# A change to a kernel

A Trainium2 kernel in raw Bass. Each change is traced through the code before it is run; then its result is given, and at the end why.

## The inputs

From the reference program:

~~~python
kernel_name = 'mk_xattn_seq_d2_seqx_r4_f3f353'
~~~

The reference program's inputs, by name, type and shape:

~~~text
x: float32 [8, 100, 512]
ctx_2048: float32 [8, 361, 512]
L0_xattn_w_q: float32 [512, 512]
L0_xattn_w_k: float32 [512, 512]
L0_xattn_w_v: float32 [512, 512]
L0_xattn_w_o: float32 [512, 512]
L0_xattn_alpha: float32 []
L1_xattn_ln1_scale: float32 [512]
L1_xattn_ln1_offset: float32 [512]
L1_xattn_wq1: float32 [512, 2048]
L1_xattn_bq1: float32 [2048]
L1_xattn_wk1: float32 [512, 2048]
L1_xattn_bk1: float32 [2048]
L1_xattn_wv1: float32 [512, 2048]
L1_xattn_bv1: float32 [2048]
L1_xattn_wo1: float32 [2048, 512]
L1_xattn_bo1: float32 [512]
L1_xattn_bias_k1: float32 [1, 1, 16, 128]
L1_xattn_bias_v1: float32 [1, 1, 16, 128]
L1_xattn_ln2_scale: float32 [512]
L1_xattn_ln2_offset: float32 [512]
L1_xattn_wq2: float32 [512, 2048]
L1_xattn_bq2: float32 [2048]
L1_xattn_wk2: float32 [512, 2048]
L1_xattn_bk2: float32 [2048]
L1_xattn_wv2: float32 [512, 2048]
L1_xattn_bv2: float32 [2048]
L1_xattn_wo2: float32 [2048, 512]
L1_xattn_bo2: float32 [512]
L1_xattn_bias_k2: float32 [1, 1, 16, 128]
L1_xattn_bias_v2: float32 [1, 1, 16, 128]
L1_xattn_ln_mlp_scale: float32 [512]
L1_xattn_ln_mlp_offset: float32 [512]
L1_xattn_w_fc1: float32 [512, 2048]
L1_xattn_b_fc1: float32 [2048]
L1_xattn_w_fc2: float32 [2048, 512]
L1_xattn_b_fc2: float32 [512]
~~~

## The kernel

This version passes the check below. Parts that the changes do not touch are left out, as marked.

~~~python
from contextlib import ExitStack
import numpy as np
import concourse.bass as bass
from concourse import mybir
F32 = mybir.dt.float32
F32R = mybir.dt.float32r
ACT = mybir.ActivationFunctionType
ALU = mybir.AluOpType
AX_X = mybir.AxisListType.X
P = 128
B, L, D = 8, 100, 512
S = 361
T = S + 1
H = 16
DC = D // P
HALVES = 2
TURNS = HALVES
NB = B // HALVES
# ... lines 19 to 22 left out
LAYERS = 2
FB = 16
# ... lines 25 to 32 left out
BLOCKS = [(j * BLK, min(BLK, H * L - j * BLK)) for j in range(-(-H * L // BLK))]
UNITS = [(0, 1), (2, 3), (4, 5), (6, 7), (8, 9), (10, 11, 12)]
WIDE = 350
PT_STEP = BLK + 1
STEPS = [(k, b) for k in range(len(UNITS)) for b in range(NB)]
LATE = (2, 4)
ASIDE = (7, 12, 15)
PIECES = {
    "start": "q0 q1 k0 q2 k1 k2",
    (0, 0, "a"): "q3", (0, 1, "a"): "k3", (0, 1, "b"): "q4", (0, 2, "a"): "k4",
    (1, 1, "a"): "v0", (1, 1, "b"): "v1", (1, 2, "a"): "q5 o0", (1, 2, "b"): "q6 k5", (1, 3, "a"): "o1 k6",
    (2, 0, "b"): "q7 v2 v3 o2 k7 v4", (2, 1, "a"): "o3", (2, 1, "m"): "q8", (2, 1, "b"): "o4",
    (2, 2, "a"): "k8", (2, 2, "b"): "q9", (2, 3, "a"): "k9",
    (3, 1, "a"): "v5", (3, 1, "b"): "v6", (3, 2, "a"): "q10 o5", (3, 2, "b"): "q11 k10", (3, 3, "a"): "o6 k11",
    (4, 0, "b"): "q12 v7 v8 o7 k12 v9", (4, 1, "a"): "o8", (4, 1, "m"): "q13", (4, 1, "b"): "o9",
    (4, 2, "a"): "k13", (4, 2, "b"): "q14", (4, 3, "a"): "k14",
    (5, 0, "b"): "q15 v10 o10 k15",
    "end": "v11 v12 v13 o11 v14 o12 v15 o13 o14 o15",
}
PLACES = ["start"] + [(k, b, place) for k, b in STEPS for place in "amb"] + ["end"]
KINDS = "qkvo"
def pieces(place):
    return [(word[0], int(word[1:])) for word in PIECES.get(place, "").split()]
ORDER = [piece for place in PLACES for piece in pieces(place)]
W_AT = {piece: i for i, piece in enumerate(ORDER)}
OUTPUTS = {"q": 1, "k": DC, "v": 1, "o": DC}
R_AT = {piece: sum(OUTPUTS[kind] for kind, _ in ORDER[:i]) for i, piece in enumerate(ORDER)}
R_LAYER = sum(OUTPUTS[kind] for kind, _ in ORDER)
W_LAYER = len(ORDER)
# ... lines 62 to 67 stand in the diff
T_AT = {at: i for i, at in enumerate(TURNED)}
S_AT = {at: i for i, at in enumerate(SCORED)}
S_LAYER = len(S_AT)
PARTS = [2 if len(unit) == 2 else DC for unit in UNITS]
U_AT = {(k, b): sum(PARTS[kk] for kk, _ in STEPS[:i]) for i, (k, b) in enumerate(STEPS)}
U_LAYER = sum(PARTS[k] for k, _ in STEPS)
UNIT_OF = [next(k for k, unit in enumerate(UNITS) if sum(BLOCKS[unit[-1]]) >= (h + 1) * L) for h in range(H)]
def build(nc, xT_d, ctxT_d, ctx_d, l0w_d, alpha_d, head_w_d, cols_d, rows_d, norm_d, mlp_w_d, mlp_b_d, out_d):
    s0_d = nc.dram_tensor("s0_scratch", (H * N,), F32).ap()
    diff_d = nc.dram_tensor("diff_scratch", (LAYERS * H, P), F32).ap()
    dv_d = nc.dram_tensor("dv_scratch", (2, LAYERS * H * P), F32).ap()
    with ExitStack() as ctx:
        def sb(name, shape, dt=F32, stack=ctx):
            return stack.enter_context(nc.sbuf_tensor(name, shape, dt))
        def split(name, shape, stack=ctx):
            return sb(name + "_hi", shape, F32R, stack), sb(name + "_lo", shape, F32R, stack)
        def sem(name):
            return ctx.enter_context(nc.semaphore(name))
        ident = sb("ident", [P, P])
        mean_w = sb("mean_w", [P, P])
        zero_col = sb("zero_col", [P, 1])
        eps_col = sb("eps_col", [P, 1])
        alpha_col = sb("alpha_col", [P, 1])
        flag = sb("flag", [P, 1])
        unused = sb("unused", [P, 1])
        stats = sb("stats", [P, 2, 4])
        norm_p = sb("norm_p", [P, DC, 3])
        cols = sb("cols", [P, 4, LAYERS * H])
        mlp_b = sb("mlp_b", [P, FB])
        k_dot = sb("k_dot", [P, LAYERS * H])
        s0_bias = sb("s0_bias", [H, LAYERS])
        w0_hi, w0_lo = split("w0", [P, DC, LAYERS * H])
# ... lines 100 to 103 left out
        r_hi = sb("ctx_rows_hi", [P, NB * 3, D], F32R)
# ... lines 105 to 108 left out
        r_lo = sb("ctx_rows_lo", [P, NB * 3, D], F32R)
# ... lines 110 to 113 left out
        with ExitStack() as single:
# ... lines 115 to 117 left out
            with ExitStack() as batches:
# ... lines 119 to 123 left out
                w0 = sb("w0", [P, DC, LAYERS * H], F32, batches)
# ... lines 125 to 127 left out
            rows_both = sb("rows_both", [LAYERS * H, 2, 2, P], F32, single)
            diff = sb("diff", [LAYERS * H, 2, P], F32, single)
            dv_hi, dv_lo = split("dv", [LAYERS * H, P], single)
# ... lines 131 to 142 left out
        with ExitStack() as layer_start:
            s0_rows = sb("s0_rows", [H, N], F32, layer_start)
# ... lines 145 to 159 left out
        alpha_ld, cols_ld, mlp_b_ld = sems("alpha_ld cols_ld mlp_b_ld")
# ... lines 161 to 170 left out
        rows_ld, diff_s, diff_out, kw_s, kw_sum, w0_hi_s, w0_s, kdot_s, kdot_done, b0_mm, b0_s = sems(
            "rows_ld diff_s diff_out kw_s kw_sum w0_hi_s w0_s kdot_s kdot_done b0_mm b0_s")
# ... lines 173 to 209 left out
            f0, f1 = BLOCKS[UNITS[k][0]][0], sum(BLOCKS[UNITS[k][-1]])
            turn = min(f1, (f0 // RING + 1) * RING)
            return [(0, turn - f0, ring(f0, turn - f0))] + [(turn - f0, f1 - f0, ring(turn, f1 - turn))] * (f1 > turn)
        def pt_columns(k, x):
            f0, rows = BLOCKS[UNITS[k][x]]
            start = f0 - BLOCKS[UNITS[k][0]][0]
            return slice(start, start + rows)
        def x_is(half, blocks):
            return half * (LAYERS + 1) + (blocks + 1)
        def later_out(j, turn, m):
            n = (0, DC, 2 * DC)[j + turn] + m
            return n, bank[1 + n % 3][:, 0:N]
        def norm_at(half, l):
            return half * 6 + l * 2
        block = ctx.enter_context(nc.Block())
        @block.sync
        def _(sp):
            def load_ctx_columns(use, b):
                sp.dma_start(c_in[:, :, b * T:(b + 1) * T], ctxT_d[use % TURNS * NB + b]).then_inc(ct_ld[b], 16)
            def load_ctx_rows(use, b):
                rows = ctx_d[use % TURNS * NB + b].rearrange("(t p) d -> p t d", p=CH)
                sp.dma_start(r_in[0:CH, 3 * b:3 * b + 3, :], rows).then_inc(cr_ld[b], 16)
            def load_stage(use, src):
                sp.dma_start(stage[use % STAGES][:, :], src).then_inc(stage_ld[use % STAGES], 16)
            def load_key_weights(i):
                wait(sp, kw_s, i - KEYS + 1)
# ... lines 236 to 260 stand in the diff
                sp.wait_ge(ls_mm, b + 1)
                load_ctx_columns(1, b)
                sp.wait_ge(lu_mm, b + 1)
                load_ctx_rows(1, b)
                load_key_weights(8 + b)
            for i in range(12, 18):
                load_key_weights(i)
            sp.wait_ge(lr_done, 2 * DC)
            sp.dma_start(out_d[1], xT[:, :, :]).then_inc(landed, 16)
            for i in range(18, LAYERS * H):
                load_key_weights(i)
            def load_weights(ph, i):
                kind, h = ORDER[i]
                wait(sp, stage_free, ph * W_LAYER + i - STAGES + 1)
                load_stage(ph * W_LAYER + i, head_w_d[((ph % LAYERS) * H + h) * 4 + KINDS.index(kind)])
            def load_bias_rows(ph, pair):
                if pair >= 2:
                    sp.wait_ge(y_mm, ph * R_LAYER + R_AT["v", 2 * pair - 3] + 1)
                elif ph > 0:
                    sp.wait_ge(y_mm, ph * R_LAYER)
                else:
                    sp.wait_ge(rows_clear, 2)
                    sp.wait_ge(dv_out, 32)
                at = ((ph % LAYERS) * H + 2 * pair) * P
                for row, part in ((0, 0), (32, 0), (64, 1)):
                    sp.dma_start(dv3[row:row + 1, pair % 2, :].bitcast(F32), dv_d[part:part + 1, at:at + 2 * P])\
                      .then_inc(dv_ld[pair % 2], 16)
            def load_norm(half, l):
                sp.wait_ge(x_ready, x_is(half, l))
                sp.dma_start(norm_p[:, :, :], norm_d[l]).then_inc(norm_ld, 16)
            for half in range(HALVES):
                for l in range(LAYERS):
                    ph = half * LAYERS + l
                    early = WBUFS + STAGES
                    if l == 0:
                        for i in range(early):
                            load_weights(ph, i)
                    load_norm(half, l)
                    sp.wait_ge(s0_row, ph + 1)
                    wait(sp, s_col, ph * S_LAYER)
                    sp.dma_start(s0_d.rearrange("(h n) -> h n", n=N), s0_rows[:, :]).then_inc(s0_out, 16)
                    sp.wait_ge(s0_out, ph * 16 + 16)
                    whole = len(BLOCKS) - 1
                    rows0 = s0_d[0:whole * BLK * NB].rearrange("(j p b) -> p j b", p=BLK, b=NB)
                    rows1 = s0_d[whole * BLK * NB:H * N].rearrange("(p b) -> p b", b=NB)
                    sp.dma_start(s0_cols[0:112, 0:whole, :], rows0[0:112]).then_inc(s0_ld, 16)
                    sp.dma_start(s0_cols[112:BLK, 0:whole, :], rows0[112:BLK]).then_inc(s0_ld, 16)
                    sp.dma_start(s0_cols[0:BLOCKS[whole][1], whole, :], rows1).then_inc(s0_ld, 16)
                    for i in range(early, W_LAYER):
                        load_weights(ph, i)
                        if ORDER[i][0] == "v" and ORDER[i][1] % 2 == 0:
                            load_bias_rows(ph, ORDER[i][1] // 2)
                    if l + 1 < LAYERS:
                        for i in range(early):
                            load_weights(ph + 1, i)
                sp.wait_ge(x_ready, x_is(half, LAYERS))
                sp.dma_start(norm_p[:, :, :], norm_d[LAYERS]).then_inc(norm_ld, 16)
                for fb in range(FB):
# ... lines 319 to 328 stand in the diff
                    sp.dma_start(out_d[half, :, m, :], y_out[:, m, :]).then_inc(landed, 16)
            sp.wait_ge(landed, (HALVES * DC + 1) * 16)
        @block.gpsimd
        def _(pool):
            def copy(out, in_):
                return nc.gpsimd.tensor_tensor(out, in_, zero_col[0:in_.shape[0], :].broadcast_to(tuple(in_.shape)), ALU.add)
            nc.gpsimd.memset(zero_col[:, :], 0.0).then_inc(const0, 1)
            nc.gpsimd.memset(ident[:, :], 0.0).then_inc(const0, 1)
            pool.wait_ge(const0, 2)
            nc.gpsimd.affine_select(out=ident[:, :], in_=ident[:, :], compare_op=ALU.not_equal, fill=1.0, base=0,
                                    pattern=[[-1, P]], channel_multiplier=1).then_inc(const_ready, 1)
            def ctx_rows_lo(use, b):
                at = slice(3 * b, 3 * b + 3)
                pool.wait_ge(cr_hi_s, use * NB + b + 1)
                nc.gpsimd.tensor_tensor(r_lo[0:CH, at, :], r_in[0:CH, at, :], r_hi[0:CH, at, :].bitcast(F32),
                                        ALU.subtract).then_inc(cr_lo_s, 1)
            def key_diff():
                pool.wait_ge(rows_ld, 16)
                nc.gpsimd.tensor_tensor(diff[:, :, :], rows_both[:, :, 1, :], rows_both[:, :, 0, :], ALU.subtract)\
                  .then_inc(diff_s, 1)
                pool.wait_ge(diff_s, 1)
                copy(dv_hi[:, :], diff[:, 1, :]).then_inc(dv_hi_s, 1)
                pool.wait_ge(dv_hi_s, 1)
                nc.gpsimd.tensor_tensor(dv_lo[:, :], diff[:, 1, :], dv_hi[:, :].bitcast(F32), ALU.subtract)\
                  .then_inc(dv_lo_s, 1)
                pool.wait_ge(cols_ld, 16)
                nc.gpsimd.tensor_tensor(k_dot[:, :], cols[:, BIAS_K, :], cols[:, BK, :], ALU.subtract).then_inc(kdot_s, 1)
                pool.wait_ge(kdot_s, 1)
                nc.gpsimd.tensor_tensor(k_dot[:, :], k_dot[:, :], cols[:, BQ, :], ALU.mult).then_inc(kdot_done, 1)
            def key_weights(i):
                pool.wait_ge(kb_ld[i % KEYS], i // KEYS * 32 + 32)
                wait(pool, kw_sum, i - 1)
                nc.gpsimd.tensor_tensor(kw[:, i % 2, :, :], key_stage[:, i % KEYS, :].rearrange("p (c k) -> p c k", k=P),
                                        kb[:, i % KEYS, :].unsqueeze(1).broadcast_to((P, DC, P)), ALU.mult).then_inc(kw_s, 1)
            def split_weights(ph, i):
                use = ph * W_LAYER + i
                held = stage[use % STAGES][:, :]
                hi, lo = w_hi[i % WBUFS][:, :], w_lo[i % WBUFS][:, :]
                pool.wait_ge(stage_ld[use % STAGES], use // STAGES * 16 + 16)
                if i >= WBUFS:
                    user = ORDER[i - WBUFS]
                    pool.wait_ge(y_mm, ph * R_LAYER + R_AT[user] + OUTPUTS[user[0]])
                elif ph > 0:
                    pool.wait_ge(y_mm, ph * R_LAYER)
                copy(hi, held).then_inc(w_hi_s, 1)
                pool.wait_ge(w_hi_s, ph * W_LAYER + i + 1)
                nc.gpsimd.tensor_tensor(lo, held, hi.bitcast(F32), ALU.subtract).then_inc(stage_free, 1)
            keys = iter(range(LAYERS * H))
# ... lines 377 to 393 stand in the diff
                    ph = half * LAYERS + l
                    for i in range(W_LAYER):
                        if ph == 0 and i == WBUFS - 1:
                            pool.wait_ge(w0_s, LAYERS)
                            pool.wait_ge(dv_out, 32)
                            pool.wait_ge(lr_mm, 3 * DC)
                            nc.gpsimd.memset(dv3[:, :, :].bitcast(F32), 0.0).then_inc(rows_clear, 1)
                            nc.gpsimd.memset(pb3[:, :, :].bitcast(F32), 0.0).then_inc(rows_clear, 1)
                        split_weights(ph, i)
                pool.wait_ge(x_ready, x_is(half, LAYERS))
                def w1_low(k):
                    pool.wait_ge(w1_hi_s, half * FB + k + 1)
                    nc.gpsimd.tensor_tensor(w1_lo[:, k % 2, :], mlp_stage[k % 4][:, 0, :],
                                            w1_hi[:, k % 2, :].bitcast(F32), ALU.subtract).then_inc(w1_ready, 1)
                def w2_low(k):
                    pool.wait_ge(w2_hi_s, half * FB + k + 1)
                    nc.gpsimd.tensor_tensor(w2_lo[:, k % 2, :], mlp_stage[k % 4][:, 1, :],
                                            w2_hi[:, k % 2, :].bitcast(F32), ALU.subtract).then_inc(w2_ready, 1)
                again = half + 1 < HALVES
                w1_low(0)
                w2_low(0)
                w1_low(1)
                for fb in range(FB):
                    if fb + 2 < FB:
# ... lines 418 to 425 stand in the diff
                pe.matmul(out, a_h, x_hi, start=start, stop=False)
                pe.matmul(out, a_h, x_lo, start=False, stop=False)
                return pe.matmul(out, a_l, x_hi, start=False, stop=stop)
            def product(out, a_h, a_l, x_hi, x_lo):
                for c in range(DC):
                    mm = mm3(out, a_h(c), a_l(c), x_hi(c), x_lo(c), start=(c == 0), stop=(c == DC - 1))
                return mm
            def key_bias():
                pe.wait_ge(kdot_done, 1)
                pe.wait_ge(lu_copied, TURNS * NB)
                for l in range(LAYERS):
                    mm = pe.matmul(bank[7][0:H, l:l + 1], k_dot[:, l * H:(l + 1) * H], mean_w[:, 0:1])
                mm.then_inc(b0_mm, 1)
            def single_head():
                for j in range(2):
                    for c in range(DC):
                        pe.wait_ge(l0w_ld[j * DC + c], 32)
                        for g in range(DC):
                            mm = pe.matmul(bank[j * DC + g], chunk(l0w[2 * j][:, c, :], g), l0w[2 * j + 1][:, c, :],
                                           start=(c == 0), stop=(c == DC - 1))
                            if c == DC - 1:
                                mm.then_inc(lw_mm, 1)
                def queries0():
                    pe.wait_ge(x_lo_s, 1)
                    pe.wait_ge(lw_lo, DC)
# ... lines 451 to 502 left out
                for g in range(TURNS * NB):
# ... lines 504 to 526 left out
            def norm_sums(k2):
# ... lines 528 to 532 left out
                for n in range(2):
                    pe.wait_ge(n_sq, k2 + n + 1)
# ... lines 535 to 538 left out
            def layer(half, l):
                ph = half * LAYERS + l
                pe.wait_ge(x_ready, x_is(half, l))
                norm_sums(norm_at(half, l))
                if ph == 0:
                    pe.wait_ge(w0_s, LAYERS)
                pe.wait_ge(n_lo, norm_at(half, l) + 2)
                first = slice(l * H, (l + 1) * H)
                product(bank[PT_BANK][0:H, 0:N], lambda c: w0_hi[:, c, first], lambda c: w0_lo[:, c, first],
# ... lines 548 to 566 left out
                def values(h):
                    k = UNIT_OF[h]
                    last = ph * U_LAYER + U_AT[k, NB - 1]
                    pe.wait_ge(pb_hi, ph * len(STEPS) + STEPS.index((k, NB - 1)) + 1)
                    pe.wait_ge(pb_lo, ph * len(STEPS) + STEPS.index((k, NB - 1)) + 1)
# ... lines 572 to 578 left out
                    pe.wait_ge(dv_ld[h // 2 % 2], (ph * (H // 4) + h // 4 + 1) * 48)
# ... lines 580 to 628 left out
                pe.wait_ge(ct_lo_s, (TURNS + half) * NB)
                pe.wait_ge(cr_lo_s, (TURNS + half) * NB)
# ... lines 631 to 666 left out
            def mlp_block(half):
                pe.wait_ge(x_ready, x_is(half, LAYERS))
                norm_sums(norm_at(half, LAYERS))
                pe.wait_ge(n_lo, norm_at(half, LAYERS) + 2)
# ... lines 671 to 688 left out
            single_head()
            for half in range(HALVES):
# ... lines 691 to 694 left out
        def _(act):
            def copy(out, in_):
                return nc.scalar.activation(out, in_, ACT.Copy)
            def ctx_columns_hi(use, b):
                ctx_b = slice(b * T, (b + 1) * T)
                act.wait_ge(ct_ld[b], use * 16 + 16)
                copy(c_hi[:, :, ctx_b], c_in[:, :, ctx_b]).then_inc(ct_hi_s, 1)
            def ctx_rows_hi(use, b):
                at = slice(3 * b, 3 * b + 3)
                act.wait_ge(cr_ld[b], use * 16 + 16)
                copy(r_hi[0:CH, at, :], r_in[0:CH, at, :]).then_inc(cr_hi_s, 1)
            def single_head():
# ... lines 707 to 741 left out
                ctx_columns_hi(0, 0)
                ctx_rows_hi(0, 0)
                ctx_columns_hi(0, 1)
                weights_hi(0)
                ctx_rows_hi(0, 1)
                ctx_columns_hi(0, 2)
                weights_hi(1)
                queries0_hi(0)
                ctx_rows_hi(0, 2)
                queries0_hi(1)
                ctx_columns_hi(0, 3)
                queries0_hi(2)
                queries0_hi(3)
                ctx_rows_hi(0, 3)
                exp0(0)
                exp0(1)
                for g in range(TURNS * NB):
# ... lines 759 to 770 left out
                    if g == 2:
                        ctx_columns_hi(1, 0)
                        ctx_rows_hi(1, 0)
                    if g == 3:
                        queries1_hi(2)
                        turned_hi(g)
                        ctx_columns_hi(1, 1)
                        queries1_hi(3)
                        ctx_rows_hi(1, 1)
                        exp0(4)
                        ctx_columns_hi(1, 2)
                        ctx_rows_hi(1, 2)
                        exp0(5)
                    if g == 4:
                        ctx_columns_hi(1, 3)
                        ctx_rows_hi(1, 3)
# ... lines 787 to 789 left out
            def norm_act(k2, after_roots, next_function):
                load_table(ACT.Sqrt)
                for n in range(2):
                    act.wait_ge(n_cen, k2 + n + 1)
                    nc.scalar.activation(sq[:, n, :, :], cen[:, n, :, :], ACT.Square).then_inc(n_sq, 1)
                for n in range(2):
                    act.wait_ge(n_var, k2 + n + 1)
# ... lines 797 to 800 left out
                for n in range(2):
                    act.wait_ge(n_scaled, k2 + n + 1)
# ... lines 803 to 806 left out
            def layer(half, l):
                ph = half * LAYERS + l
                if ph == 0:
                    act.wait_ge(b0_mm, 1)
                    nc.scalar.activation(s0_bias[:, :], bank[7][0:H, 0:LAYERS], ACT.Copy, scale=HEAD_SCALE * D)\
                        .then_inc(b0_s, 1)
                norm_act(norm_at(half, l), lambda: None, ACT.Exp)
                act.wait_ge(n_lo, norm_at(half, l) + 2)
# ... lines 815 to 817 left out
                nc.scalar.activation(s0_rows[:, :].rearrange("h (q b) -> h b q", b=NB),
                                     bank[PT_BANK][0:H, 0:N].rearrange("h (b q) -> h b q", q=L), ACT.Identity,
# ... lines 820 to 824 left out
                def bias_of(kind, h):
                    return cols[:, kind, l * H + h:l * H + h + 1]
# ... lines 827 to 851 left out
                def probs_hi(k, b, x):
# ... lines 853 to 856 left out
                    wait(act, pb_hi, ph * len(STEPS) + STEPS.index((k, b)))
# ... lines 858 to 916 left out
            def mlp_block(half):
                def w1_high(k):
                    act.wait_ge(mstage_ld[k % 4], half * (FB // 4 * 16) + k // 4 * 16 + 16)
                    if k >= 2:
                        act.wait_ge(g_mm, half * FB + k - 1)
                    copy(w1_hi[:, k % 2, :], mlp_stage[k % 4][:, 0, :]).then_inc(w1_hi_s, 1)
                def w2_high(k):
                    act.wait_ge(mstage_ld[k % 4], half * (FB // 4 * 16) + k // 4 * 16 + 16)
                    if k >= 2:
                        act.wait_ge(m_mm, (half * FB + k - 1) * DC)
                    copy(w2_hi[:, k % 2, :], mlp_stage[k % 4][:, 1, :]).then_inc(w2_hi_s, 1)
                again = half + 1 < HALVES
                norm_act(norm_at(half, LAYERS), lambda: w1_high(0), ACT.Gelu)
                w2_high(0)
                w1_high(1)
                act.wait_ge(n_lo, norm_at(half, LAYERS) + 2)
                for fb in range(FB):
                    act.wait_ge(g_mm, half * FB + fb + 1)
                    if fb >= 2:
                        act.wait_ge(g_lo_s, half * FB + fb - 1)
                    nc.scalar.activation(gelu[:, fb % 2, :], bank[fb % 2][:, 0:N], ACT.Gelu, bias=mlp_b[:, fb:fb + 1])\
                      .then_inc(g_gelu, 1)
                    act.wait_ge(g_gelu, half * FB + fb + 1)
                    if fb >= 2:
                        act.wait_ge(m_mm, (half * FB + fb - 1) * DC)
                    copy(g_hi[:, fb % 2, :], gelu[:, fb % 2, :]).then_inc(g_hi_s, 1)
                    if fb + 2 < FB:
# ... lines 944 to 952 stand in the diff
                for l in range(LAYERS):
                    layer(half, l)
                mlp_block(half)
        @block.vector
        def _(dve):
            sub = ALU.subtract
            def low(out, value, hi):
                return nc.vector.tensor_tensor(out, value, hi.bitcast(F32), sub)
            def low_biased(out, value, bias, hi):
                return nc.vector.scalar_tensor_tensor(out=out, in0=value, scalar=bias, in1=hi.bitcast(F32), op0=ALU.add,
                                                      op1=sub)
            def low_scaled(out, value, scale, hi):
                return nc.vector.scalar_tensor_tensor(out=out, in0=value, scalar=scale, in1=hi.bitcast(F32), op0=ALU.mult,
                                                      op1=sub)
            def block_done():
                nc.vector.memset(flag[:, :], 0.0).then_inc(x_ready, 1)
            def ctx_columns_lo(use, b):
                dve.wait_ge(ct_hi_s, use * NB + b + 1)
                ctx_b = slice(b * T, (b + 1) * T)
                low(c_lo[:, :, ctx_b], c_in[:, :, ctx_b], c_hi[:, :, ctx_b]).then_inc(ct_lo_s, 1)
            def key_sums(i):
                dve.wait_ge(kw_s, i + 1)
                nc.vector.tensor_reduce(w0[:, :, i], kw[:, i % 2, :, :], AX_X, ALU.add).then_inc(kw_sum, 1)
            def key_parts():
                dve.wait_ge(kw_sum, LAYERS * H)
                nc.vector.tensor_copy(w0_hi[:, :, :], w0[:, :, :]).then_inc(w0_hi_s, 1)
                dve.wait_ge(w0_hi_s, 1)
                low(w0_lo[:, :, :], w0[:, :, :], w0_hi[:, :, :]).then_inc(w0_s, LAYERS)
            def single_head():
# ... lines 982 to 1002 left out
                    nc.vector.reciprocal(st[:, 3:4], st[:, 2:3]).then_inc(ls_rcp, 1)
                    dve.wait_ge(ls_rcp, g + 1)
                    nc.vector.tensor_scalar(p, p, st[:, 3:4], None, ALU.mult).then_inc(ls_norm, 1)
                def probs0_lo(g):
                    dve.wait_ge(lp_hi, g + 1)
                    low(p0_lo[0:CH, g % 2, :, :].rearrange("p t q -> p (t q)"), bank[6][0:CH, 0:3 * L],
                        p0_hi[0:CH, g % 2, :, :].rearrange("p t q -> p (t q)")).then_inc(lp_lo, 1)
                def turned_lo(g):
                    u_hi, u_lo = attended(g // NB)
                    dve.wait_ge(lu_hi, g + 1)
                    low(u_lo[:, :, batch(g % NB)], bank[0][:, 0:DC * L].rearrange("p (m q) -> p m q", q=L),
                        u_hi[:, :, batch(g % NB)]).then_inc(lu_lo, 1)
                def residual(turn, m):
                    n, out = later_out(1, turn, m)
                    dve.wait_ge(lr_mm, n + 1)
                    nc.vector.scalar_tensor_tensor(out=xT[:, m, :], in0=out, scalar=alpha_col[:, 0:1],
                                                   in1=(xT, x1)[turn][:, m, :], op0=ALU.mult, op1=ALU.add)\
                        .then_inc(lr_done, 1)
                keys = iter(range(LAYERS * H))
                def some_key_sums(count):
                    for _ in range(count):
                        key_sums(next(keys))
                dve.wait_ge(x_hi_s, 1)
                low(h_lo[:, :, :], xT[:, :, :], h_hi[:, :, :]).then_inc(x_lo_s, 1)
                ctx_columns_lo(0, 0)
                ctx_columns_lo(0, 1)
# ... lines 1029 to 1035 stand in the diff
                queries0_lo(2)
# ... lines 1037 to 1044 stand in the diff
                for g in range(TURNS * NB):
                    turn, b = divmod(g, NB)
                    if b < 2:
                        normalise0(g + 1)
                    probs0_lo(g)
                    if g == 0:
                        dve.wait_ge(x_hi_s, 2)
                        low(x1_lo[:, :, :], x1[:, :, :], x1_hi[:, :, :]).then_inc(x_lo_s, 1)
                    if b < 2:
                        maxima0(g + 2)
                        if b == 1:
                            normalise0(g + 2)
                    elif turn == 0:
                        queries1_lo(b - 2)
                    else:
# ... lines 1060 to 1067 stand in the diff
                        queries1_lo(2)
# ... lines 1069 to 1099 stand in the diff
                    for c in range(DC):
                        f = nc.vector.tensor_scalar(cen[:, n, c, :], cen[:, n, c, :],
                                                    norm_p[:, c, SCALE_COL:SCALE_COL + 1], None, ALU.mult)
                    f.then_inc(n_by_scale, 1)
                for n in range(2):
                    dve.wait_ge(n_sd, k2 + n + 1)
                    nc.vector.reciprocal(rstd[:, n, :], rstd[:, n, :]).then_inc(n_rstd, 1)
                    dve.wait_ge(n_by_scale, k2 + n + 1)
                    dve.wait_ge(n_rstd, k2 + n + 1)
                    r = rstd[:, n, :].unsqueeze(1).broadcast_to((P, DC, NQ))
                    nc.vector.tensor_tensor(cen[:, n, :, :], cen[:, n, :, :], r, ALU.mult).then_inc(n_scaled, 1)
                for n in range(2):
                    dve.wait_ge(n_hi, k2 + n + 1)
                    for c in range(DC):
                        f = low_biased(h_lo[:, c, piece(n)], cen[:, n, c, :], norm_p[:, c, OFFSET_COL:OFFSET_COL + 1],
                                       h_hi[:, c, piece(n)])
                    f.then_inc(n_lo, 1)
                for c in range(DC):
                    r = nc.vector.tensor_scalar(xT[:, c, :], xT[:, c, :], norm_p[:, c, RES_COL:RES_COL + 1], None,
                                                ALU.add)
# ... lines 1120 to 1126 stand in the diff
                    return columns(bank[R_BANK + n % RBUFS][:, 0:N])
                def hi_made(kind, h, m=0):
                    at = W_AT[kind, h]
                    dve.wait_ge(y_hi, ph * (R_LAYER - H * DC) + sum(OUTPUTS[x] for x, _ in ORDER[:at] if x != "o") + m + 1)
                def bias_of(kind, h):
                    return cols[:, kind, l * H + h:l * H + h + 1]
                def queries_lo(h):
                    hi_made("q", h)
                    q_hi, q_lo = made_queries(h)
                    low_biased(q_lo, made("q", h), bias_of(BQ, h), q_hi).then_inc(y_done, 1)
                def through_keys_lo(h):
                    for m in range(DC):
                        hi_made("k", h, m)
                        low_scaled(a_lo[:, m, :, slot(h)], made("k", h, m), HEAD_SCALE, a_hi[:, m, :, slot(h)])\
                            .then_inc(y_done, 1)
                def values_lo(h):
                    hi_made("v", h)
                    low_biased(a_lo[:, 0, :, slot(h)], made("v", h), bias_of(BV, h), a_hi[:, 0, :, slot(h)])\
                        .then_inc(y_done, 1)
                def add_output(h):
                    for m in range(DC):
                        n = ph * R_LAYER + R_AT["o", h] + m
                        dve.wait_ge(y_mm, n + 1)
                        nc.vector.tensor_tensor(columns(xT[:, m, :]), made("o", h, m), columns(xT[:, m, :]), ALU.add)\
                            .then_inc(y_done, 1)
                def run_pieces(place):
# ... lines 1153 to 1172 left out
                def probs_lo(k, b, x):
# ... lines 1174 to 1177 left out
                    wait(dve, pb_lo, ph * len(STEPS) + STEPS.index((k, b)))
# ... lines 1179 to 1235 left out
                        run_pieces((k, b, "b"))
                        if len(UNITS[k]) == 3:
                            maxima(k, b, 2)
                            probs_lo(k, b, 1)
                            normalise(k, b, 2)
                    before = k, b
                probs_lo(*before, len(UNITS[before[0]]) - 1)
                first_rows_lo(*before)
                attended_lo(*before)
                run_pieces("end")
                dve.wait_ge(y_done, (ph + 1) * R_LAYER)
                block_done()
            def mlp_block(half):
                again = half + 1 < HALVES
                norm_dve(norm_at(half, LAYERS), half * 3 + 2)
                def gate_lo(fb):
                    dve.wait_ge(g_hi_s, half * FB + fb + 1)
                    low(g_lo[:, fb % 2, :], gelu[:, fb % 2, :], g_hi[:, fb % 2, :]).then_inc(g_lo_s, 1)
                gate_lo(0)
                for fb in range(FB):
                    last = fb == FB - 1
                    if not last:
                        gate_lo(fb + 1)
                    if again and last:
                        dve.wait_ge(xn_ld, 16)
                    for m in range(DC):
# ... lines 1262 to 1275 stand in the diff
                for l in range(LAYERS):
                    layer(half, l)
                mlp_block(half)
def kernel(**inputs):
    import concourse.bacc as _bacc
    from concourse import mybir as _mybir
    from concourse.bass_utils import run_bass_kernel_spmd as _run
    a = {k: np.asarray(v) for k, v in inputs.items()}
    def rows(m):
        return np.moveaxis(m.reshape(m.shape[:-2] + (m.shape[-2] // P, P, m.shape[-1])), -3, -2)
    def head_cols(m):
        return rows(np.moveaxis(m.reshape(D, H, P), 1, 0)).reshape(H, P, D)
    def both(name):
        return np.stack([a[f"L1_xattn_{name}1"], a[f"L1_xattn_{name}2"]])
    def layer_w(i):
        w = {n: a[f"L1_xattn_{n}{i}"] for n in ("wq", "wk", "wv", "wo")}
        return np.stack([head_cols(w["wq"]), w["wk"].T.reshape(H, P, D), head_cols(w["wv"]), w["wo"].reshape(H, P, D)], 1)
    def norm_cols(*names):
        return np.stack([a[f"L1_xattn_{n}"].reshape(DC, P).T for n in names], 2)
    x = a["x"].reshape(HALVES, N, D)[::-1]
    context = np.concatenate([a["ctx_2048"][NB:], a["ctx_2048"][:NB]])
    zero = np.zeros_like(context[:, :1])
    context = np.concatenate([zero, context, zero], 1)
    arrays = {
        "xT": rows(x.transpose(0, 2, 1)),
# ... lines 1301 to 1305 left out
        "head_w": np.concatenate([layer_w(1), layer_w(2)]).reshape(LAYERS * H * 4, P, D),
        "cols": np.stack([both(n).reshape(LAYERS * H, P).T for n in ("bq", "bk", "bv", "bias_k")], 1),
        "rows": np.stack([both(n).reshape(LAYERS * H, P) for n in ("bk", "bias_k", "bv", "bias_v")], 1)
        .reshape(LAYERS * H, 2, 2, P),
# ... lines 1310 to 1312 left out
        "mlp_b": a["L1_xattn_b_fc1"].reshape(FB, P).T,
# ... lines 1314 to 1319 left out
    out = nc.dram_tensor("out_dram", (HALVES, P, DC, N), F32, kind="ExternalOutput").ap()
# ... lines 1321 to 1323 left out
~~~

## The check

Each version is built for the chip and then run in the instruction-level simulator with its race detector on. The run must end, and the outputs must be finite and agree with the reference within bounds. A version can fail by a data race, a semaphore race, a deadlock, NaN or inf, wrong values, a read of memory that it has not written, or a refusal by the build. The simulator fills memory that was never written with NaN and refuses most reads of bytes that still belong to an earlier tile.

## Change 1, to the kernel above

~~~diff
--- before.py
+++ after.py
@@ -62,6 +62,8 @@
 RBUFS = 3
 WBUFS = 4
 KEYS = 4
+CTX_COLUMNS_AT = (5, 7, 9, 11)
+CTX_ROWS_AT = (6, 8, 10, 12)
 STAGES = 2
 TURNED = [(k, b, x) for k, b in STEPS for x in range(len(UNITS[k]))]
 SCORED = sorted(TURNED, key=lambda at: (at[0], *((at[2], at[1]) if at[0] in LATE and at[1] < 2 else (2, at[1])), at[2]))
@@ -236,25 +238,25 @@
                 sp.dma_start(kb[:, i % KEYS, :], diff_d[i].partition_broadcast(P)).then_inc(kb_ld[i % KEYS], 16)
                 sp.dma_start(key_stage[:, i % KEYS, :], head_w_d[i * 4 + KINDS.index("q")]).then_inc(kb_ld[i % KEYS], 16)
             sp.dma_start(xT[:, :, :], xT_d[0]).then_inc(x_ld[0], 16)
-            sp.dma_start(cols[:, :, :], cols_d).then_inc(cols_ld, 16)
-            sp.dma_start(rows_both[:, :, :, :], rows_d).then_inc(rows_ld, 16)
             load_ctx_columns(0, 0)
             load_ctx_rows(0, 0)
+            sp.dma_start(rows_both[:, :, :, :], rows_d).then_inc(rows_ld, 16)
+            sp.dma_start(cols[:, :, :], cols_d).then_inc(cols_ld, 16)
+            for b in range(1, NB):
+                load_ctx_columns(0, b)
+                load_ctx_rows(0, b)
             sp.wait_ge(diff_s, 1)
             sp.dma_start(diff_d, diff[:, 0, :]).then_inc(diff_out, 16)
             sp.wait_ge(dv_lo_s, 1)
             sp.dma_start(dv_d[0].rearrange("(h k) -> h k", k=P), dv_hi[:, :].bitcast(F32)).then_inc(dv_out, 16)
             sp.dma_start(dv_d[1].rearrange("(h k) -> h k", k=P), dv_lo[:, :].bitcast(F32)).then_inc(dv_out, 16)
-            for b in range(1, NB):
-                load_ctx_columns(0, b)
-                load_ctx_rows(0, b)
-            sp.dma_start(alpha_col[:, :], alpha_d.partition_broadcast(P)).then_inc(alpha_ld, 16)
-            sp.dma_start(mlp_b[:, :], mlp_b_d).then_inc(mlp_b_ld, 16)
             sp.wait_ge(diff_out, 16)
             for i in range(4):
                 load_key_weights(i)
             sp.wait_ge(lw_mm, 8)
             sp.dma_start(x1[:, :, :], xT_d[1]).then_inc(x_ld[1], 16)
+            sp.dma_start(alpha_col[:, :], alpha_d.partition_broadcast(P)).then_inc(alpha_ld, 16)
+            sp.dma_start(mlp_b[:, :], mlp_b_d).then_inc(mlp_b_ld, 16)
             for i in range(4, 8):
                 load_key_weights(i)
             for b in range(NB):
@@ -319,10 +321,9 @@
                     if fb >= 4:
                         sp.wait_ge(w2_ready, half * FB + fb - 3)
                     sp.dma_start(mlp_stage[fb % 4][:, :, :], mlp_w_d[fb]).then_inc(mstage_ld[fb % 4], 16)
-                    if half + 1 < HALVES and fb == 3:
-                        for b in range(NB):
-                            load_ctx_columns(TURNS, b)
-                            load_ctx_rows(TURNS, b)
+                    if half + 1 < HALVES and 4 <= fb < 4 + 2 * NB:
+                        (load_ctx_columns, load_ctx_rows)[fb % 2](TURNS, (fb - 4) // 2)
+                    if half + 1 < HALVES and fb == 4 + 2 * NB:
                         sp.dma_start(x_next[:, :, :], out_d[1]).then_inc(xn_ld, 16)
                 for m in range(DC):
                     sp.wait_ge(m_add, half * FB * DC + (DC * (FB - 1) + m + 1))
@@ -377,17 +378,20 @@
             def some_key_weights(count):
                 for _ in range(count):
                     key_weights(next(keys))
+            key_diff()
             ctx_rows_lo(0, 0)
-            key_diff()
             ctx_rows_lo(0, 1)
-            some_key_weights(6)
             ctx_rows_lo(0, 2)
             some_key_weights(2)
             ctx_rows_lo(0, 3)
-            some_key_weights(2)
-            for b in range(NB):
-                ctx_rows_lo(1, b)
-                some_key_weights(2)
+            some_key_weights(6)
+            ctx_rows_lo(1, 0)
+            some_key_weights(4)
+            ctx_rows_lo(1, 1)
+            some_key_weights(3)
+            ctx_rows_lo(1, 2)
+            some_key_weights(3)
+            ctx_rows_lo(1, 3)
             some_key_weights(LAYERS * H - 18)
             for half in range(HALVES):
                 for l in range(LAYERS):
@@ -418,8 +422,8 @@
                         w1_low(fb + 2)
                     if fb + 1 < FB:
                         w2_low(fb + 1)
-                    if again and fb % 4 == 3:
-                        ctx_rows_lo(TURNS, fb // 4)
+                    if again and fb in CTX_ROWS_AT:
+                        ctx_rows_lo(TURNS, CTX_ROWS_AT.index(fb))
         @block.tensor
         def _(pe):
             def mm3(out, a_h, a_l, x_hi, x_lo, start=True, stop=True):
@@ -944,9 +948,10 @@
                         w1_high(fb + 2)
                     if fb + 1 < FB:
                         w2_high(fb + 1)
-                    if again and fb % 4 == 2:
-                        ctx_columns_hi(TURNS, fb // 4)
-                        ctx_rows_hi(TURNS, fb // 4)
+                    if again and fb in CTX_COLUMNS_AT:
+                        ctx_columns_hi(TURNS, CTX_COLUMNS_AT.index(fb))
+                    if again and fb in CTX_ROWS_AT:
+                        ctx_rows_hi(TURNS, CTX_ROWS_AT.index(fb))
             single_head()
             act.wait_ge(const_ready, 3)
             for half in range(HALVES):
@@ -1029,7 +1034,6 @@
                 weights_lo(0)
                 ctx_columns_lo(0, 2)
                 weights_lo(1)
-                some_key_sums(4)
                 queries0_lo(0)
                 queries0_lo(1)
                 ctx_columns_lo(0, 3)
@@ -1037,8 +1041,6 @@
                 queries0_lo(3)
                 dve.wait_ge(lw_mm, 8)
                 nc.vector.memset(prob0[:, :, 0:1], 0.0)
-                some_key_sums(2)
-                dve.wait_ge(alpha_ld, 16)
                 maxima0(0)
                 normalise0(0)
                 maxima0(1)
@@ -1060,8 +1062,8 @@
                         residual(0, b)
                     if b > 0:
                         turned_lo(g - 1)
-                    if 0 < g < 3:
-                        some_key_sums(1)
+                    if g < 3:
+                        some_key_sums((2, 3, 3)[g])
                     if g == 2:
                         ctx_columns_lo(1, 0)
                     if g == 3:
@@ -1069,31 +1071,33 @@
                         turned_lo(g)
                         ctx_columns_lo(1, 1)
                         queries1_lo(3)
+                        dve.wait_ge(alpha_ld, 16)
+                        some_key_sums(2)
                         residual(0, 0)
                         maxima0(4)
                         normalise0(4)
                         residual(0, 1)
                         ctx_columns_lo(1, 2)
                         maxima0(5)
+                        some_key_sums(2)
                     if g == 4:
-                        some_key_sums(2)
                         ctx_columns_lo(1, 3)
-                    if 4 < g < 7:
+                    if 3 < g < 7:
                         some_key_sums(3)
                 turned_lo(7)
                 dve.wait_ge(landed, 16)
                 for m in range(DC):
                     some_key_sums(2)
                     residual(1, m)
-                some_key_sums(LAYERS * H - 24)
-                key_parts()
                 dve.wait_ge(lr_done, 3 * DC)
                 block_done()
-            def norm_dve(k2, norms):
+                return lambda: (some_key_sums(LAYERS * H - 29), key_parts())
+            def norm_dve(k2, norms, beside_squares=lambda: None):
                 for n in range(2):
                     dve.wait_ge(n_mean, k2 + n + 1)
                     mean = bank[5 + n][:, 0:NQ].unsqueeze(1).broadcast_to((P, DC, NQ))
                     nc.vector.tensor_tensor(cen[:, n, :, :], xT[:, :, piece(n)], mean, sub).then_inc(n_cen, 1)
+                beside_squares()
                 dve.wait_ge(norm_ld, norms * 16 + 16)
                 for n in range(2):
                     dve.wait_ge(n_sq, k2 + n + 1)
@@ -1120,7 +1124,7 @@
                 r.then_inc(n_res, 1)
             def layer(half, l):
                 ph = half * LAYERS + l
-                norm_dve(norm_at(half, l), half * 3 + l)
+                norm_dve(norm_at(half, l), half * 3 + l, last_keys if ph == 0 else lambda: None)
                 dve.wait_ge(landed, half * (DC * 16) + 16)
                 def made(kind, h, m=0):
                     n = R_AT[kind, h] + m
@@ -1262,14 +1266,14 @@
                         dve.wait_ge(m_mm, (half * FB + fb) * DC + m + 1)
                         nc.vector.tensor_tensor((y_out if last else xT)[:, m, :], bank[2 + m][:, 0:N],
                                                 xT[:, m, :], ALU.add).then_inc(m_add, 1)
-                    if again and fb % 4 == 2:
-                        ctx_columns_lo(TURNS, fb // 4)
+                    if again and fb in CTX_COLUMNS_AT:
+                        ctx_columns_lo(TURNS, CTX_COLUMNS_AT.index(fb))
                 if again:
                     dve.wait_ge(m_add, (half + 1) * FB * DC)
                     nc.vector.tensor_copy(xT[:, :, :], x_next[:, :, :]).then_inc(x_ready, 1)
             nc.vector.memset(mean_w[:, :], 1.0 / D).then_inc(const_ready, 1)
             nc.vector.memset(eps_col[:, :], EPS).then_inc(const_ready, 1)
-            single_head()
+            last_keys = single_head()
             dve.wait_ge(cols_ld, 16)
             dve.wait_ge(mlp_b_ld, 16)
             for half in range(HALVES):
~~~

### Trace

1. The diff, hunk by hunk.
 - Constants: `CTX_COLUMNS_AT` and `CTX_ROWS_AT` are added.
 - SP start: `rows_both`, `cols`, `c_in`, `r_in`, `alpha_col` and `mlp_b` loads are reordered around the `diff_s` and `lw_mm` waits.
 - SP MLP: the `c_in`/`r_in` reloads move from fb 3 to fb 4..11, and `x_next` to fb 12.
 - Pool start: `key_diff`, `ctx_rows_lo` and `some_key_weights` are reordered (`kw`, `kw_s`, `r_lo`).
 - Pool, ACT and DVE MLP: the context splits move to the new fb values.
 - DVE start: `some_key_sums` calls are redistributed (`kw`, `w0`, `kw_sum`), and the `alpha_ld` wait moves to g == 3.
 - DVE end: the last sums and `key_parts` move into a lambda called from `norm_dve` after `n_cen`.

2. Do the counts still cover 32 heads? Pool: 2+6+4+3+3 = 18, then `LAYERS * H - 18` = 14, which makes 32. DVE: g = 0,1,2 give 2+3+3 = 8; g = 3 gives 2+2, reaching 12; g = 4,5,6 give 9, reaching 21; the m loop gives 8, reaching 29; the lambda takes the last 3. Both totals close at 32.

3. SP start. `key_diff` waits `rows_ld` 16 and `cols_ld` 16, and both loads are issued before SP's `wait_ge(diff_s, 1)`. `alpha_col` is first needed by `residual(0, 0)`, and the new `dve.wait_ge(alpha_ld, 16)` stands before it. The load is issued after `lw_mm` 8, which depends on the PE's weight products and not on alpha. `mlp_b_ld` is still awaited by DVE after `single_head()`. No missing data here.

4. Early key ring. `key_weights(i)` waits `kb_ld[i % KEYS]` and `kw_sum` i-1; `key_sums(i)` waits `kw_s` i+1. First trips: kw 0 and 1 need no sum, and loads 0..3 precede `lw_mm`. DVE sums 0,1 come at g = 0. kw 4 needs `kw_sum` 3, that is sum 2 at g = 1. SP's load 8 needs `kw_s` 5, met by kw 4. kw 7 needs `kw_sum` 6, that is sum 5 at g = 2, and load 7 is issued before SP's `ls_mm` loop. Sum 7 at g = 2 needs `kw_s` 8, and Pool makes kw 7 before `ctx_rows_lo(1, 0)`. Closed through g = 2.

5. Middle trip, g = 3. Sums 8,9 need kw 8,9. Pool first does `ctx_rows_lo(1, 0)`, fed by ACT's `ctx_rows_hi(1, 0)` at g == 2. Loads 8 and 9 stand in SP's b = 0 and b = 1 trips. Sums 10,11 need loads 10,11, the latter behind `lu_mm` 4. DVE has already run `turned_lo(3)`, which waits `lu_hi` 4, a copy that ACT makes only after that PE result. Pool's kw 11 needs `kw_sum` 10, met by sum 9. This passes.

6. g = 4 and 5. Sums 12,13,14 need `kw_s` 15. SP issues loads 12..17 with waits `kw_s` 9..14. Pool's `ctx_rows_lo(1, 1)` needs ACT's g == 3 copy. kw 14 needs `kw_sum` 13, which sum 12 gives. Sums 15,16,17 need kw 15..17, behind `ctx_rows_lo(1, 2)`, whose ACT part is also at g == 3. kw 17 needs `kw_sum` 16 from sum 15, and load 17 needs `kw_s` 14. All met.

7. g = 6. The call `some_key_sums(3)` under `if 3 < g < 7` takes indices 18,19,20. Who feeds 18? `key_sums(18)` waits `kw_s` 19. Pool's `key_weights(18)` waits `kb_ld[2]` at 18//4*32+32 = 160, five pairs of loads: i = 2, 6, 10, 14, 18. Loads 2..14 give 128. Load 18 stands in SP after these lines: `sp.wait_ge(lr_done, 2 * DC)`, the store `out_d[1]` from `xT`, then `for i in range(18, LAYERS * H)`.

8. When is `lr_done` 8? `residual(turn, m)` increments it once per m and waits `lr_mm` at n+1, with n from `(0, DC, 2 * DC)[1 + turn] + m`. So there are three families of four: the j = 0 outputs, `residual(0, ·)` and `residual(1, ·)`. The final wait is `lr_done` 3*DC = 12. The store of `xT` after 8 is meant to see all of `residual(0, 0..3)`. The increment inside `queries1_lo` is not printed, but the totals 12 and 8 leave it four.

9. Where are the turn 0 residuals? `residual(0, 0)` and `residual(0, 1)` are in g == 3. The `else` branch runs `residual(0, b)` for turn 1, b >= 2: m = 2 at g = 6 and m = 3 at g = 7. At the sums of g = 6 the count is 4 + 3 = 7. The eighth increment is in g = 7, later in DVE's own program.

10. Could anything break this circle? DVE at g = 6 waits `kw_s` 19; Pool waits `kb_ld[2]` 160; SP waits `lr_done` 8; that needs DVE at g = 7. No other printed line loads key slot 2 with head 18. Before the change, sums reached 4+2+1+1+2+3+3 = 16 by the end of g = 6, so indices 0..15 only, and head 18 came after `turned_lo(7)`, past `residual(0, 3)`. The old split therefore kept clear of SP's store and the new one does not. The cycle does not depend on timing.

11. Remaining places. In the MLP, SP at fb = 4 loads columns 0 and at fb = 5 rows 0, up to rows 3 at fb = 11; `w2_ready` fb-3 is at most 8 there. ACT takes columns at 5,7,9,11 and rows at 6,8,10,12, DVE and Pool likewise, and each `use * NB + b + 1` count keeps order. Before fb 5, w2_low reaches k = 5, so SP passes fb = 4. x_next comes at fb 12 and DVE waits `xn_ld` at fb 15. Whether `x_next` shares bytes with another tensor is in omitted lines.

12. The lambda. `key_parts` produces `w0_s`, awaited by PE after `norm_sums`. ACT's Square needs only `n_cen`, issued before `beside_squares()`. This has no cycle of its own.

13. Weighing: the circle of steps 7 to 10 lies in the opening part and is met on every schedule, ahead of anything in the MLP. The one unprinted piece is the fourfold increment of the j = 0 family, which the waits 8 and 12 fix. The forecast is a deadlock at DVE's nineteenth key sum.

Verdict before the run: it deadlocks (chance of passing: 4 in 100).

### Result

The version deadlocked.

~~~text
DeadlockException: Deadlock detected!
simulate(): machine quiescent with 12 timeline(s) still parked — deadlock:
  Core 0: PL waits for SP, SP waits for DVE, DVE waits for PL.
  Core 0: PL is stuck at I-1031 (EventSemaphore, just before kernel.py:362): kb_ld2 (Sem168) is 128 and must be >= 160. SP I-142 (DMACopy, kernel.py:238) would add 16, but comes 1 instruction after I-140, where SP is stuck; 7 more instructions would add to it.
  Core 0: SP is stuck at I-140 (DMACopy, kernel.py:271): lr_done (Sem140) is 7 and must be >= 8. DVE I-20220 (TensorScalarPtr, kernel.py:1023) would add 1, but comes 4 instructions after I-20212, where DVE is stuck; 4 more instructions would add to it.
  Core 0: DVE is stuck at I-20212 (TensorReduce, kernel.py:980): kw_s (Sem158) is 18 and must be >= 19. PL I-1032 (TensorTensor, kernel.py:362) would add 1, but comes 1 instruction after I-1031, where PL is stuck
~~~

## Trying a fix

Steps 7 to 10 found this circle: `kb_ld2` 128 of 160 on Pool, `lr_done` 7 of 8 on SP, `kw_s` 18 of 19 on DVE. The three sums of g = 6 must follow `residual(0, 3)`; moved to g = 7, they keep later totals.

~~~diff
--- before.py
+++ after.py
@@ -1083,5 +1083,5 @@
                     if g == 4:
                         ctx_columns_lo(1, 3)
-                    if 3 < g < 7:
+                    if g in (4, 5, 7):
                         some_key_sums(3)
                 turned_lo(7)
~~~

By the end of g = 6 DVE has taken 18 sums, which the loads before SP's `lr_done` wait feed. At g = 7, `residual(0, 3)` raises `lr_done` to 8 before sums 18 to 20, so SP can store and load head 18. The m loop and lambda keep 8 and 3. The main risk is a second fault hidden until now: left-out allocations may let `kw` or `w0` share bytes with the norm's tensors, which the lambda now runs beside. Chance of passing: 77 in 100.

The patched version passed the check.

The run confirms that the cycle is gone; the patched version was not run on a chip. The patch cures the fault and only moves the key sums of g = 6 to g = 7. "must follow `residual(0, 3)`" holds only while loads 18 to 20 stand behind `sp.wait_ge(lr_done, 2 * DC)`; moving those three loads ahead of the wait is another place to mend. Moving load 18 alone would leave DVE waiting at index 19. The forecast's shared bytes are a guess at left-out allocations, and no hunk was tested alone.

## Why change 1 failed

The rule comes from the code and the message: a semaphore wait must not stand, in its own queue, ahead of an instruction without which it cannot be met, directly or through the waits of other queues. The order on SP also stands in the passing kernel; there the sums before g = 7 stopped short of the loads behind SP's wait. A chip would hang too (not run): the Trainium skill's page "Debugging Trainium Hangs" names an unsatisfiable set of semaphore waits as a usual cause.

The trace in hindsight. The forecast was right. Step 7 decided it by following index 18 to the load behind SP's wait; steps 9 and 10 closed the circle. Step 8 rested on left-out lines for the first four increments of `lr_done`; the printed value 7, less the three residuals before it, settles that there were four. The failing run does not reach the MLP order of step 11 or the lambda of step 12; the patched version keeps both and passed. Whether `x_next` shares bytes stays undecided by printed lines.

To carry over. When consumers of a buffered ring are moved earlier on one engine, find the highest index now consumed before each point, and check that its load does not stand on the loading queue behind a wait that this same engine satisfies, directly or through other engines, only later.
